# Residual graph layer: normalised nodes, leaky edge messages, mean aggregation

A Trainium2 kernel in raw Bass, and a series of changes to it. Each change is traced through the code, then its result is given.

The kernel normalises 3125 node rows, applies a ReLU, projects them and stores the projection in DRAM. It then walks 116 groups of up to seven 128-edge tiles. For each group the tensor engine forms the edge term in PSUM, the scalar engine copies it into `ring`, gpsimd gathers add projected source rows for up to six tiles (the `pick` matmuls add them for the seventh), the scalar engine multiplies by the leaky slope into `low_ps`, and the vector engine takes the maximum and splits the message into three bf16 parts. One-hot matmuls sum messages and counts per destination window into `sum_ps`, which the vector engine adds into `sums`; the last two groups, `LATE` and `LAST`, have their own tail, where `own_part` and `keep_u` also compute each node's own term through PSUM banks 2 and 3. Two slots in most per-group buffers and counting semaphores order the engines, and a final pass multiplies the sums by `w2b_sb`, scales by inverse degree and adds bias and residual.

## The inputs

The reference program's inputs, by name, type and shape:

~~~text
x: float32 [3125, 128]
src: int32 [103125]
dst: int32 [103125]
edge_attr_3: float32 [103125, 3]
L0_gnn_W1: float32 [128, 131]
L0_gnn_W2: float32 [128, 256]
L0_gnn_b2: float32 [128]
~~~

## The kernel

This version passes the check below.

~~~python
import numpy as np
P = 128
NODES, EDGES, EDIM = 3125, 103125, 3
F = 128
SLOPE, EPS = 0.01, 1e-5
TPG = 7
GROUP = TPG * P
GROUPS = -(-EDGES // GROUP)
DMA_TILES = TPG - 1
LAST_TILES = -(-(EDGES - (GROUPS - 1) * GROUP) // P)
assert LAST_TILES < TPG
LAST_STAGED = GROUPS + 1
KE = TPG * EDIM
PAIRS = ((0, 0), (0, 1), (0, 2), (1, 0), (1, 1), (2, 0))
KS = len(PAIRS) * KE
assert KS <= P
LOOPED = 2 * ((GROUPS - 5) // 2)
LATE, LAST = GROUPS - 2, GROUPS - 1
LATE_CUT = 4
LATE_PIECES = ((0, LATE_CUT), (LATE_CUT, TPG))
assert LATE_CUT * F == 512
TILES = -(-NODES // P)
FULL = NODES // P
REST = NODES - FULL * P
TPC = 5
CHUNKS = TILES // TPC
NPAD = TILES * P
WIN = 64
SHIFT = 6
assert NPAD >= NODES + 1 + WIN - 1
BANK = 512
SLOT_CREDIT = 2
def build(nc, x, src_cols, src_last, dst_cols, dst_rows, edge_rows, split_signs, w1a, w1b_rows, w2a, w2b, b2, proj, src_narrow, out):
    import concourse.bass as bass
    from concourse import mybir
    from contextlib import ExitStack
    fp32, bf16, i32, i16 = mybir.dt.float32, mybir.dt.bfloat16, mybir.dt.int32, mybir.dt.int16
    ALU, ACT, AX = mybir.AluOpType, mybir.ActivationFunctionType, mybir.AxisListType
    ds = bass.ds
    with ExitStack() as ctx:
        def sb(name, shape, dt=fp32):
            return ctx.enter_context(nc.sbuf_tensor(name, shape, dt))
        def sem(name):
            return ctx.enter_context(nc.semaphore(name))
        x_sb = sb("x_sb", [P, TILES, F])
        norm = sb("norm", [P, TILES, F])
        h_t = sb("h_t", [F, NPAD])
        p_sb = sb("p_sb", [P, TILES, F])
        u_sb = sb("u_sb", [P, TILES, F])
        stats = sb("stats", [P, TILES, 6])
        mv = sb("mv", [P, TILES, 2])
        std = sb("std", [P, TILES])
        rstd = sb("rstd", [P, TILES])
        eps = sb("eps", [P, 1])
        ident = sb("ident", [P, P])
        w1a_sb = sb("w1a_sb", [F, F])
        w2a_sb = sb("w2a_sb", [F, F])
        w2b_sb = sb("w2b_sb", [F, F])
        b2_all = sb("b2_all", [P, F])
        w_raw = sb("w_raw", [KS, TPG * F])
        w_rest = sb("w_rest", [KS, TPG * F])
        w_split = sb("w_split", [KS, TPG * F])
        signs = sb("signs", [KS, 4])
        src_sb = sb("src_sb", [P, (LAST_STAGED + 1) * TPG], i32)
        dst_i = sb("dst_i", [P, GROUPS * TPG], i32)
        dst_n = sb("dst_n", [P, GROUPS * TPG], i16)
        dst_g = sb("dst_g", [GROUPS, GROUP], i32)
        span = sb("span", [GROUPS, 2], i32)
        trips = sb("trips", [GROUPS, 2], i32)
        meta = sb("meta", [1, GROUPS, 2], i32)
        columns = sb("columns", [P, NPAD], i16)
        idx = sb("idx", [P, 2, TPG], i32)
        ring = sb("ring", [P, 2, TPG, F])
        e_raw = sb("e_raw", [KS, 2, P])
        e_rest = sb("e_rest", [KS, 2, P])
        e_split = sb("e_split", [KS, 2, P])
        t_sb = sb("t_sb", [P, 2, TPG, F])
        t_rest = sb("t_rest", [P, 2, TPG, F])
        t_low = sb("t_low", [P, 2, TPG, F], bf16)
        hot = sb("hot", [P, 2, TPG, WIN], bf16)
        hot_x = sb("hot_x", [P, TPG, WIN], bf16)
        ones_b = sb("ones_b", [P, P], bf16)
        sums = sb("sums", [F, 2, NPAD])
        last_i = sb("last_i", [GROUPS, P], i32)
        last_n = sb("last_n", [GROUPS, P], i16)
        src_all = sb("src_all", [P, 2, P], i16)
        node_of = sb("node_of", [P, TILES, P], i16)
        hot_t = sb("hot_t", [P, 2, TILES, P], bf16)
        p_parts = sb("p_parts", [P, TILES, 3, F], bf16)
        degree = sb("degree", [P, TILES])
        inv_degree = sb("inv_degree", [P, TILES])
        p_rest = norm
        res = norm
        def upper(a):
            return a.bitcast(bf16).rearrange("p (f h) -> p f h", h=2)[:, :, 1]
        ps = ctx.enter_context(nc.psum_tensor("ps", [P, 8, BANK], fp32))
        flat = ps[:, :, :].rearrange("p b c -> p (b c)")
        edge_ps = flat[:, 0:DMA_TILES * F]
        last_ps = [ps[:, 2, 0:F], ps[:, 3, 0:F]]
        sum_ps = [flat[:, 4 * BANK:4 * BANK + 2 * WIN], flat[:, 5 * BANK:5 * BANK + 2 * WIN]]
        sum_x = flat[:, 4 * BANK + 2 * P:4 * BANK + 2 * P + 2 * WIN]
        late_x = [flat[:, b * BANK + 3 * P:b * BANK + 3 * P + WIN] for b in (4, 5)]
        low_ps = flat[:, 6 * BANK:6 * BANK + TPG * F]
        count_ps = [ps[:, n, 0:WIN] for n in range(2)]
        count_x = [ps[:, n, WIN:2 * WIN] for n in range(2)]
        degree_cols = ps[:, 1, 4 * WIN:4 * WIN + TILES]
        wide = [flat[:, 2 * b * BANK:2 * b * BANK + TPC * P] for b in range(4)]
        x_in = [sem(f"x_in{c}") for c in range(CHUNKS)]
        rest_zero = sem("rest_zero")
        early, consts = sem("early"), sem("consts")
        w1_in, w2_in, b2_in = sem("w1_in"), sem("w2_in"), sem("b2_in")
        signs_in, w1b_in = sem("signs_in"), sem("w1b_in")
        w_resting, w_ready = sem("w_resting"), sem("w_ready")
        e_resting, split_ready = sem("e_resting"), sem("split_ready")
        src_in, dst_in, dstg_in = sem("src_in"), sem("dst_in"), sem("dstg_in")
        stats_done, mv_done, std_done, rstd_done = sem("stats_done"), sem("mv_done"), sem("std_done"), sem("rstd_done")
        norm_done, turned, h_done = sem("norm_done"), sem("turned"), sem("h_done")
        proj_ps, proj_sb, proj_out = sem("proj_ps"), sem("proj_sb"), sem("proj_out")
        u_ps, u_done, u_biased = sem("u_ps"), sem("u_done"), sem("u_biased")
        span_done, dif_done, trips_done, meta_in, dstf_done = (
            sem("span_done"), sem("dif_done"), sem("trips_done"), sem("meta_in"), sem("dstf_done"))
        narrow_in, narrowed, narrow_out = sem("narrow_in"), sem("narrowed"), sem("narrow_out")
        parts0, parts1, parts2 = sem("parts0"), sem("parts1"), sem("parts2")
        staged = sem("staged")
        pool_tick = sem("pool_tick")
        late_gathered = sem("late_gathered")
        gathered = [sem("gathered0"), sem("gathered1")]
        edge_in = [sem("edge_in0"), sem("edge_in1")]
        src_all_in = [sem("src_all_in0"), sem("src_all_in1")]
        edge_done, filled, picked, last_filled, hott_ready = (
            sem("edge_done"), sem("filled"), sem("picked"), sem("last_filled"), sem("hott_ready"))
        low_done, t_ready, rest_ready, parts_ready, hot_ready = (
            sem("low_done"), sem("t_ready"), sem("rest_ready"), sem("parts_ready"), sem("hot_ready"))
        sums_ready, summed = sem("sums_ready"), sem("summed")
        counts_ready, counted, all_counted = sem("counts_ready"), sem("counted"), sem("all_counted")
        xhot_ready, xsums_ready, xsummed = sem("xhot_ready"), sem("xsums_ready"), sem("xsummed")
        degree_ps, degree_done, inv_done = sem("degree_ps"), sem("degree_done"), sem("inv_done")
        fin_ps, fin_mean, fin_sum, fin_relu, out_done = sem("fin_ps"), sem("fin_mean"), sem("fin_sum"), sem("fin_relu"), sem("out_done")
        U_STEPS = -(-TILES // 4)
        U_BEFORE = 2
        U_EARLY = 2
        U_AFTER = 5
        U_MIDDLE = 3
        OUT_TILES = BANK // F
        OUT_STEPS = -(-TILES // OUT_TILES)
        assert OUT_STEPS == 7
        def out_tiles(n):
            return n * OUT_TILES, min((n + 1) * OUT_TILES, TILES)
        def out_ps(n):
            lo, hi = out_tiles(n)
            return ps[:, n, 0:(hi - lo) * F].rearrange("p (t f) -> p t f", f=F)
        def on_pool(n):
            return n in (0, 2)
        POOL_RESTS = 4
        rest1 = [sem(f"rest1_{c}") for c in range(CHUNKS)]
        def take_first_part(engine, c):
            tiles = slice(c * TPC, (c + 1) * TPC)
            engine.tensor_tensor(p_rest[:, tiles, :], p_sb[:, tiles, :], p_parts[:, tiles, 0, :], ALU.subtract).then_inc(rest1[c], 1)
        fin_done = [sem(f"fin_done{n}") for n in range(OUT_STEPS)]
        block = ctx.enter_context(nc.Block())
        proj_rows = proj.rearrange("(t p) f -> p t f", p=P)
        out_rows = out[0:FULL * P, :].rearrange("(t p) f -> p t f", p=P)
        x_rows = x[0:FULL * P, :].rearrange("(t p) f -> p t f", p=P)
        @block.sync
        def _(sp):
            for c in range(CHUNKS):
                t1 = min((c + 1) * TPC, FULL)
                sp.dma_start(x_sb[:, c * TPC:t1, :], x_rows[:, c * TPC:t1, :]).then_inc(x_in[c], 16)
            sp.wait_ge(rest_zero, 1)
            sp.dma_start(x_sb[0:REST, FULL, :], x[FULL * P:NODES, :]).then_inc(x_in[CHUNKS - 1], 16)
            sp.dma_start(last_i[:, :], src_last).then_inc(narrow_in, 16)
            sp.dma_start(signs[:, :], split_signs).then_inc(signs_in, 16)
            sp.dma_start(w_raw[:, :], w1b_rows).then_inc(w1b_in, 16)
            sp.dma_start(src_sb[:, :], src_cols).then_inc(src_in, 16)
            for s in range(2):
                sp.dma_start(e_raw[:, s, :], edge_rows[s]).then_inc(edge_in[s], 16)
            sp.dma_start(dst_g[:, :], dst_rows).then_inc(dstg_in, 16)
            sp.dma_start(dst_i[:, :], dst_cols).then_inc(dst_in, 16)
            sp.wait_ge(narrowed, 1)
            sp.dma_start(src_narrow, last_n[:, :]).then_inc(narrow_out, 16)
            sp.wait_ge(narrow_out, 16)
            def load_sources(g, s):
                sp.dma_start(src_all[:, s, :], src_narrow[ds(g, 1), :].to_broadcast([P, P])).then_inc(src_all_in[s], 16)
            load_sources(0, 0)
            load_sources(1, 1)
            for c in range(CHUNKS):
                sp.wait_ge(proj_sb, c + 1)
                sp.dma_start(proj_rows[:, c * TPC:(c + 1) * TPC, :], p_sb[:, c * TPC:(c + 1) * TPC, :]).then_inc(proj_out, 16)
            def load_edges(g, s):
                sp.wait_ge(split_ready, g - 1)
                sp.dma_start(e_raw[:, s, :], edge_rows[ds(g, 1)].rearrange("a k e -> (a k) e")).then_inc(edge_in[s], 16)
            def next_sources(g, s):
                sp.wait_ge(hott_ready, g - 1)
                load_sources(g, s)
            for g in (2, 3):
                load_edges(g, g % 2)
            next_sources(2, 0)
            load_edges(4, 0)
            next_sources(3, 1)
            with sp.Fori(1, LOOPED // 2 + 1) as i:
                for s in (1, 0):
                    load_edges(i * 2 + 4 - s, s)
                    next_sources(i * 2 + 3 - s, 1 - s)
            for g in range(LOOPED + 1, LATE - 2):
                load_edges(g + 4, g % 2)
                next_sources(g + 3, (g + 1) % 2)
            for n in (1, 0, 3, 4, 2, 5, 6):
                sp.wait_ge(fin_done[n], 1)
                lo, hi = out_tiles(n)
                if lo < FULL:
                    sp.dma_start(out_rows[:, lo:min(hi, FULL), :], res[:, lo:min(hi, FULL), :]).then_inc(out_done, 16)
            sp.dma_start(out[FULL * P:NODES, :], res[0:REST, FULL, :]).then_inc(out_done, 16)
            sp.wait_ge(out_done, 16 * (-(-FULL // OUT_TILES) + 1))
        @block.gpsimd
        def _(pool):
            nc.gpsimd.memset(x_sb[:, FULL, :], 0.0).then_inc(rest_zero, 1)
            nc.gpsimd.memset(eps[:, :], EPS).then_inc(early, 1)
            nc.gpsimd.memset(ident[:, :], 0.0).then_inc(early, 1)
            pool.wait_ge(early, 2)
            nc.gpsimd.affine_select(out=ident[:, :], in_=ident[:, :], compare_op=ALU.not_equal, fill=1.0,
                                    base=0, pattern=[[-1, P]], channel_multiplier=1).then_inc(early, 1)
            nc.gpsimd.iota(node_of[:, :, :], pattern=[[P, TILES], [0, P]], base=0, channel_multiplier=1,
                           allow_small_or_imprecise_dtypes=True).then_inc(consts, 1)
            nc.gpsimd.iota(columns[:, :], pattern=[[1, NPAD]], base=0, channel_multiplier=0,
                           allow_small_or_imprecise_dtypes=True).then_inc(consts, 1)
            nc.gpsimd.memset(ones_b[:, :], 1.0).then_inc(consts, 1)
            nc.gpsimd.memset(sums[:, :, :], 0.0).then_inc(consts, 1)
            for c in range(POOL_RESTS):
                pool.wait_ge(turned, c + 1)
                pool.wait_ge(proj_sb, c + 1)
                pool.wait_ge(parts0, c + 1)
                take_first_part(nc.gpsimd, c)
            pool.wait_ge(proj_out, 16 * CHUNKS)
            def gather(g, s, tiles=DMA_TILES, late=False):
                pool.wait_ge(staged, g + 1)
                pool.sem_inc(pool_tick, 1)
                pool.wait_ge(filled, g + 1)
                pool.sem_inc(pool_tick, 1)
                for t in range(tiles):
                    signal = late_gathered if late and t < LATE_CUT else gathered[s]
                    nc.gpsimd.indirect_dma_start(
                        ring[:, s, t, :], None, proj,
                        bass.IndirectOffsetOnAxis(ap=idx[:, s, t:t + 1], axis=0),
                        compute_op=ALU.add).then_inc(signal, 16)
            gather(0, 0)
            gather(1, 1)
            with pool.Fori(1, LOOPED // 2) as i:
                for s in range(2):
                    gather(i * 2 + s, s)
            for g in range(LOOPED, LAST):
                gather(g, g % 2, late=g == LATE)
            gather(LAST, LAST % 2, LAST_TILES)
            pool.wait_ge(b2_in, 16)
            for n in range(OUT_STEPS):
                lo, hi = out_tiles(n)
                pool.wait_ge(u_done, n + 1)
                nc.gpsimd.tensor_tensor(u_sb[:, lo:hi, :], u_sb[:, lo:hi, :],
                                        b2_all[:, :].unsqueeze(1).to_broadcast([P, hi - lo, F]), ALU.add).then_inc(u_biased, 1)
            for n in range(OUT_STEPS):
                if on_pool(n):
                    tiles = slice(*out_tiles(n))
                    pool.wait_ge(fin_sum, n + 1)
                    nc.gpsimd.tensor_scalar(res[:, tiles, :], u_sb[:, tiles, :], 0.0, None, ALU.max).then_inc(fin_relu, 1)
                    pool.wait_ge(fin_relu, n // 2 + 1)
                    nc.gpsimd.tensor_tensor(res[:, tiles, :], res[:, tiles, :], x_sb[:, tiles, :], ALU.add).then_inc(fin_done[n], 1)
        @block.scalar
        def _(act):
            def inverse_std(c):
                tiles = slice(c * TPC, (c + 1) * TPC)
                act.wait_ge(mv_done, c + 1)
                nc.scalar.activation(std[:, tiles], mv[:, tiles, 1], ACT.Sqrt, bias=eps[:, 0:1]).then_inc(std_done, 1)
            act.dma_start(w1a_sb[:, :], w1a).then_inc(w1_in, 16)
            act.wait_ge(early, 3)
            inverse_std(0)
            act.dma_start(w2a_sb[:, :], w2a).then_inc(w2_in, 16)
            act.dma_start(w2b_sb[:, :], w2b).then_inc(w2_in, 16)
            act.dma_start(b2_all[:, :], b2.to_broadcast([P, F])).then_inc(b2_in, 16)
            inverse_std(1)
            def transposed_relu(c):
                act.wait_ge(turned, c + 1)
                nc.scalar.activation(h_t[:, c * TPC * P:(c + 1) * TPC * P], wide[c % 2], ACT.Relu).then_inc(h_done, 1)
            def second_part(c):
                tiles = slice(c * TPC, (c + 1) * TPC)
                act.wait_ge(rest1[c], 1)
                nc.scalar.copy(p_parts[:, tiles, 1, :], p_rest[:, tiles, :]).then_inc(parts1, 1)
            transposed_relu(0)
            inverse_std(2)
            for c in range(CHUNKS):
                if c + 1 < CHUNKS:
                    transposed_relu(c + 1)
                if c + 3 < CHUNKS:
                    inverse_std(c + 3)
                tiles = slice(c * TPC, (c + 1) * TPC)
                projected = wide[2 + c % 2].rearrange("p (t f) -> p t f", f=F)
                act.wait_ge(proj_ps, c + 1)
                nc.scalar.copy(p_sb[:, tiles, :], projected).then_inc(proj_sb, 1)
                nc.scalar.copy(p_parts[:, tiles, 0, :], projected).then_inc(parts0, 1)
            def keep_u(n):
                k = min(4, TILES - 4 * n)
                act.wait_ge(u_ps, n + 1)
                nc.scalar.copy(u_sb[:, 4 * n:4 * n + k, :], ps[:, 2 + n % 2, 0:k * P].rearrange("p (t f) -> p t f", t=k)).then_inc(u_done, 1)
            def fill(g, s):
                act.wait_ge(edge_done, g + 1)
                nc.scalar.copy(ring[:, s, 0:DMA_TILES, :].rearrange("p t f -> p (t f)"), edge_ps).then_inc(filled, 1)
            def fill_last(g, s):
                act.wait_ge(picked, g + 1)
                nc.scalar.copy(ring[:, s, DMA_TILES, :], last_ps[s]).then_inc(last_filled, 1)
            def low(g, s, uses):
                act.wait_ge(last_filled, g + 1)
                act.wait_ge(gathered[s], uses * 16 * DMA_TILES)
                if not (isinstance(g, int) and g == 0):
                    act.wait_ge(t_ready, g)
                nc.scalar.mul(low_ps, ring[:, s].rearrange("p t f -> p (t f)"), SLOPE).then_inc(low_done, 1)
            def late_low(n):
                s, (lo, hi) = LATE % 2, LATE_PIECES[n]
                if n == 0:
                    act.wait_ge(late_gathered, 16 * LATE_CUT)
                else:
                    act.wait_ge(last_filled, LATE + 1)
                    act.wait_ge(gathered[s], LATE // 2 * 16 * DMA_TILES + 16 * (DMA_TILES - LATE_CUT))
                act.wait_ge(t_ready, LATE)
                nc.scalar.mul(low_ps[:, lo * F:hi * F], ring[:, s, lo:hi].rearrange("p t f -> p (t f)"), SLOPE).then_inc(low_done, 1)
            def last_low(g, s, uses):
                act.wait_ge(gathered[s], (uses - 1) * 16 * DMA_TILES + 16 * LAST_TILES)
                act.wait_ge(t_ready, g)
                nc.scalar.mul(low_ps[:, 0:LAST_TILES * F], ring[:, s, 0:LAST_TILES].rearrange("p t f -> p (t f)"),
                              SLOPE).then_inc(low_done, 1)
            def refill(g, s):
                act.wait_ge(t_ready, g - 1)
                fill(g, s)
            fill(0, 0)
            for c in range(CHUNKS):
                second_part(c)
            fill(1, 1)
            fill_last(0, 0)
            act.wait_ge(parts0, CHUNKS)
            low(0, 0, 1)
            act.wait_ge(trips_done, 2)
            act.dma_start(meta[:, :, :], trips[:, :]).then_inc(meta_in, 16)
            refill(2, 0)
            fill_last(1, 1)
            with act.Fori(0, LOOPED // 2) as i:
                low(i * 2 + 1, 1, i + 1)
                refill(i * 2 + 3, 1)
                fill_last(i * 2 + 2, 0)
                low(i * 2 + 2, 0, i + 2)
                refill(i * 2 + 4, 0)
                fill_last(i * 2 + 3, 1)
            for g in range(LOOPED + 1, LATE):
                low(g, g % 2, g // 2 + 1)
                if g + 1 == LATE:
                    fill_last(g + 1, (g + 1) % 2)
                refill(g + 2, g % 2)
                if g + 1 < LATE:
                    fill_last(g + 1, (g + 1) % 2)
            for n in range(U_BEFORE):
                keep_u(n)
            for n in range(len(LATE_PIECES)):
                late_low(n)
            for n in range(U_BEFORE, U_AFTER):
                keep_u(n)
            last_low(LAST, LAST % 2, LAST // 2 + 1)
            for n in range(U_AFTER, U_STEPS):
                keep_u(n)
            act.wait_ge(inv_done, 1)
            for n in range(OUT_STEPS):
                act.wait_ge(fin_ps, n + 1)
                for t in range(*out_tiles(n)):
                    part = out_ps(n)[:, t % OUT_TILES, :]
                    nc.scalar.mul(part, part, inv_degree[:, t:t + 1]).then_inc(fin_mean, 1)
        @block.vector
        def _(dve):
            def normalize(c):
                tiles = slice(c * TPC, (c + 1) * TPC)
                dve.wait_ge(std_done, c + 1)
                nc.vector.reciprocal(rstd[:, tiles], std[:, tiles]).then_inc(rstd_done, 1)
                dve.wait_ge(rstd_done, c + 1)
                for t in range(c * TPC, (c + 1) * TPC):
                    nc.vector.tensor_scalar(norm[:, t, :], x_sb[:, t, :], mv[:, t, 0:1], rstd[:, t:t + 1],
                                            ALU.subtract, ALU.mult).then_inc(norm_done, 1)
            for c in range(CHUNKS):
                dve.wait_ge(x_in[c], 32 if c == CHUNKS - 1 else 16)
                for t in range(c * TPC, (c + 1) * TPC):
                    nc.vector.bn_stats(stats[:, t, :], x_sb[:, t, :]).then_inc(stats_done, 1)
                dve.wait_ge(stats_done, (c + 1) * TPC)
                for t in range(c * TPC, (c + 1) * TPC):
                    last = nc.vector.bn_aggr(mv[:, t, :], stats[:, t, :])
                last.then_inc(mv_done, 1)
                if c >= 1:
                    normalize(c - 1)
                if c == 1:
                    dve.wait_ge(narrow_in, 16)
                    nc.vector.tensor_copy(last_n[:, :], last_i[:, :]).then_inc(narrowed, 1)
            normalize(CHUNKS - 1)
            def stage(g, s):
                nc.vector.tensor_copy(idx[:, s, :], src_sb[:, ds(g * TPG, TPG)]).then_inc(staged, 1)
            def split_w(step):
                before, after, done = ((w_raw, w_rest, w_resting), (w_rest, w_split, w_ready))[step]
                if step > 0:
                    dve.wait_ge(w_resting, 1)
                nc.vector.scalar_tensor_tensor(after[:, :], upper(before[:, :]), signs[:, 2 + step:3 + step], before[:, :],
                                               ALU.mult, ALU.add).then_inc(done, 1)
            def split_edges(g, s, uses, step):
                if step == 0:
                    dve.wait_ge(edge_in[s], uses * 16)
                    before, after, done = e_raw, e_rest, e_resting
                else:
                    dve.wait_ge(e_resting, g + 1)
                    before, after, done = e_rest, e_split, split_ready
                nc.vector.scalar_tensor_tensor(after[:, s, :], upper(before[:, s, :]), signs[:, step:step + 1], before[:, s, :],
                                               ALU.mult, ALU.add).then_inc(done, 1)
            dve.wait_ge(signs_in, 16)
            dve.wait_ge(w1b_in, 16)
            split_w(0)
            split_edges(0, 0, 1, 0)
            split_w(1)
            split_edges(0, 0, 1, 1)
            dve.wait_ge(src_in, 16)
            stage(0, 0)
            stage(1, 1)
            def rest_part(c):
                dve.wait_ge(turned, c + 1)
                dve.wait_ge(proj_sb, c + 1)
                dve.wait_ge(parts0, c + 1)
                take_first_part(nc.vector, c)
            def third_part(c):
                tiles = slice(c * TPC, (c + 1) * TPC)
                dve.wait_ge(parts1, c + 1)
                nc.vector.tensor_tensor(p_parts[:, tiles, 2, :], p_rest[:, tiles, :], p_parts[:, tiles, 1, :], ALU.subtract).then_inc(parts2, 1)
            def one_hot_sources(g, s, uses):
                dve.wait_ge(src_all_in[s], uses * 16)
                nc.vector.tensor_tensor(hot_t[:, s], src_all[:, s, :].unsqueeze(1).to_broadcast([P, TILES, P]),
                                        node_of[:, :, :], ALU.is_equal).then_inc(hott_ready, 1)
            dve.wait_ge(consts, 1)
            one_hot_sources(0, 0, 1)
            for c in range(POOL_RESTS, CHUNKS):
                rest_part(c)
            split_edges(1, 1, 1, 0)
            third_part(0)
            split_edges(1, 1, 1, 1)
            for c in range(1, CHUNKS):
                third_part(c)
            one_hot_sources(1, 1, 1)
            for g in (2, 3):
                dve.wait_ge(edge_done, g - 1)
                for step in range(2):
                    split_edges(g, g % 2, 2, step)
            dve.wait_ge(dstg_in, 16)
            nc.vector.tensor_reduce(trips[:, 0:1], dst_g[:, :], AX.X, ALU.min).then_inc(span_done, 1)
            nc.vector.tensor_reduce(span[:, 1:2], dst_g[:, :], AX.X, ALU.max).then_inc(span_done, 1)
            dve.wait_ge(span_done, 2)
            nc.vector.tensor_tensor(span[:, 0:1], span[:, 1:2], trips[:, 0:1], ALU.subtract).then_inc(dif_done, 1)
            dve.wait_ge(dif_done, 1)
            nc.vector.tensor_scalar(trips[:, 1:2], span[:, 0:1], SHIFT, None, ALU.logical_shift_right).then_inc(trips_done, 2)
            dve.wait_ge(dst_in, 16)
            nc.vector.tensor_copy(dst_n[:, :], dst_i[:, :]).then_inc(dstf_done, 1)
            def one_hot(dst, g, at):
                return nc.vector.tensor_tensor(
                    dst, dst_n[:, ds(g * TPG, TPG)].unsqueeze(2).to_broadcast([P, TPG, WIN]),
                    columns[:, ds(at, WIN)].unsqueeze(1).to_broadcast([P, TPG, WIN]), ALU.is_equal)
            def accumulate(source, at):
                part = sums[:, :, ds(at, WIN)]
                return nc.vector.tensor_tensor(part, part, source.rearrange("p (a w) -> p a w", a=2), ALU.add)
            def add_row(row, source, at):
                part = sums[:, row, ds(at, WIN)]
                return nc.vector.tensor_tensor(part, part, source, ALU.add)
            prev_reg = dve.alloc_register("prev_reg")
            base_reg = dve.alloc_register("base_reg")
            extra_reg = dve.alloc_register("extra_reg")
            at_reg = dve.alloc_register("at_reg")
            def leaky_parts(low_count, s, lo=0, hi=TPG, between=lambda step: None):
                msgs, whole, rest, least = (
                    a[:, s, lo:hi].rearrange("p t f -> p (t f)") for a in (ring, t_sb, t_rest, t_low))
                dve.wait_ge(low_done, low_count)
                nc.vector.tensor_tensor(whole, msgs, low_ps[:, lo * F:hi * F], ALU.max).then_inc(t_ready, 1)
                between(0)
                dve.wait_ge(t_ready, low_count)
                nc.vector.tensor_tensor(rest, whole, upper(whole), ALU.subtract).then_inc(rest_ready, 1)
                between(1)
                dve.wait_ge(rest_ready, low_count)
                nc.vector.tensor_tensor(least, rest, upper(rest), ALU.subtract).then_inc(parts_ready, 1)
            def windows_beyond(g):
                return dve.value_load(meta[0:1, ds(g, 1), 1], min_val=0, max_val=NODES >> SHIFT)
            def extra_windows(g, base, more, added, add):
                with dve.If(more > 0):
                    dve.reg_mov(at_reg, base)
                    with dve.Fori(0, more):
                        dve.reg_add(at_reg, at_reg, WIN)
                        at = dve.snap(at_reg, min_val=0, max_val=NODES)
                        dve.reg_add(extra_reg, extra_reg, 1)
                        extras = dve.snap(extra_reg)
                        one_hot(hot_x[:, :, :], g, at).then_inc(xhot_ready, 1)
                        dve.wait_ge(summed, added)
                        dve.wait_ge(xsums_ready, extras)
                        add(at).then_inc(xsummed, 1)
                        dve.wait_ge(xsummed, extras)
            def least_node(g):
                return dve.value_load(meta[0:1, ds(g, 1), 0], min_val=0, max_val=NODES)
            def prepare_next(g, s, uses, sources=True):
                following = least_node(g + 1)
                one_hot(hot[:, 1 - s], g + 1, following).then_inc(hot_ready, 1)
                dve.reg_mov(base_reg, following)
                if sources:
                    dve.wait_ge(picked, g + 2)
                    one_hot_sources(g + 3, 1 - s, uses)
            def group(g, s, uses, full=True):
                base = dve.snap(base_reg, min_val=0, max_val=NODES)
                more = windows_beyond(g)
                dve.wait_ge(sums_ready, g + SLOT_CREDIT - 1)
                def between(step):
                    if step == 0:
                        stage(g + 2, s)
                        if full:
                            dve.wait_ge(edge_done, g + 3)
                    if full:
                        split_edges(g + 4, s, uses[1], step)
                leaky_parts(g + 1, s, between=between)
                dve.wait_ge(sums_ready, g + SLOT_CREDIT)
                dve.wait_ge(summed, g + SLOT_CREDIT - 1)
                accumulate(sum_ps[1 - s], dve.snap(prev_reg, min_val=0, max_val=NODES)).then_inc(summed, 1)
                extra_windows(g, base, more, g + SLOT_CREDIT, lambda at: accumulate(sum_x, at))
                dve.reg_mov(prev_reg, base)
                prepare_next(g, s, uses[0], full)
            def before_parts(step):
                if step == 0:
                    stage(2, 0)
                    dve.wait_ge(picked, 1)
                    one_hot_sources(2, 0, 2)
                    dve.wait_ge(edge_done, 3)
                split_edges(4, 0, 3, step)
            leaky_parts(1, 0, between=before_parts)
            dve.wait_ge(dstf_done, 1)
            dve.wait_ge(meta_in, 16)
            dve.wait_ge(consts, 4)
            dve.sem_inc(summed, SLOT_CREDIT)
            base = least_node(0)
            one_hot(hot[:, 0], 0, base).then_inc(hot_ready, 1)
            dve.reg_mov(extra_reg, 0)
            extra_windows(0, base, windows_beyond(0), SLOT_CREDIT, lambda at: accumulate(sum_x, at))
            dve.reg_mov(prev_reg, base)
            prepare_next(0, 0, 2)
            with dve.Fori(0, LOOPED // 2) as i:
                group(i * 2 + 1, 1, (i + 3, i + 3))
                group(i * 2 + 2, 0, (i + 3, i + 4))
            ends = {g: (least_node(g), windows_beyond(g)) for g in (LATE, LAST)}
            for g in range(LOOPED + 1, LATE):
                group(g, g % 2, ((g + 3) // 2 + 1, (g + 4) // 2 + 1), full=g + 4 < GROUPS)
            dve.wait_ge(sums_ready, LATE + SLOT_CREDIT)
            dve.wait_ge(summed, LATE - 1 + SLOT_CREDIT)
            accumulate(sum_ps[LAST % 2], dve.snap(prev_reg, min_val=0, max_val=NODES)).then_inc(summed, 1)
            one_hot(hot[:, LAST % 2], LAST, ends[LAST][0]).then_inc(hot_ready, 1)
            dve.wait_ge(summed, LATE + SLOT_CREDIT)
            leaky_parts(LATE + 1, LATE % 2, *LATE_PIECES[0])
            for n, g in enumerate((LATE, LAST)):
                dve.wait_ge(counts_ready, n + 1)
                if n > 0:
                    dve.wait_ge(counted, n)
                add_row(1, count_ps[n], ends[g][0]).then_inc(counted, 1)
                dve.wait_ge(counted, n + 1)
                extra_windows(g, *ends[g], LATE + SLOT_CREDIT, lambda at: add_row(1, count_x[n], at))
            dve.sem_inc(all_counted, 1)
            leaky_parts(LATE + 2, LATE % 2, *LATE_PIECES[1])
            leaky_parts(LAST + 2, LAST % 2, 0, LAST_TILES)
            dve.wait_ge(degree_ps, 1)
            nc.vector.tensor_scalar(degree[:, :], degree_cols, 1.0, None, ALU.max).then_inc(degree_done, 1)
            dve.wait_ge(degree_done, 1)
            nc.vector.reciprocal(inv_degree[:, :], degree[:, :]).then_inc(inv_done, 1)
            for g in (LATE, LAST):
                extra_windows(g, *ends[g], g + SLOT_CREDIT, lambda at: add_row(0, late_x[g % 2], at))
                dve.wait_ge(sums_ready, g + 1 + SLOT_CREDIT)
                dve.wait_ge(summed, g + SLOT_CREDIT)
                add_row(0, sum_ps[g % 2][:, 0:WIN], ends[g][0]).then_inc(summed, 1)
            for n in range(OUT_STEPS + 1):
                if n > 0 and not on_pool(n - 1):
                    tiles = slice(*out_tiles(n - 1))
                    dve.wait_ge(fin_sum, n)
                    nc.vector.scalar_tensor_tensor(res[:, tiles, :], u_sb[:, tiles, :], 0.0, x_sb[:, tiles, :],
                                                   ALU.max, ALU.add).then_inc(fin_done[n - 1], 1)
                if n < OUT_STEPS:
                    whole = u_sb[:, slice(*out_tiles(n)), :]
                    dve.wait_ge(fin_mean, min((n + 1) * OUT_TILES, TILES))
                    dve.wait_ge(u_biased, n + 1)
                    nc.vector.tensor_tensor(whole, out_ps(n), whole, ALU.add).then_inc(fin_sum, 1)
        @block.tensor
        def _(pe):
            def turn(c):
                if c >= 2:
                    pe.wait_ge(h_done, c - 1)
                for j in range(TPC):
                    t = c * TPC + j
                    pe.wait_ge(norm_done, t + 1)
                    last = nc.tensor.transpose(wide[c % 2][:, j * P:(j + 1) * P], norm[:, t, :], ident[:, :])
                last.then_inc(turned, 1)
            pe.wait_ge(early, 3)
            turn(0)
            pe.wait_ge(w1_in, 16)
            for c in range(CHUNKS):
                if c + 1 < CHUNKS:
                    turn(c + 1)
                pe.wait_ge(h_done, c + 1)
                if c >= 2:
                    pe.wait_ge(proj_sb, c - 1)
                    pe.wait_ge(parts0, c - 1)
                for j in range(TPC):
                    t = c * TPC + j
                    last = nc.tensor.matmul(wide[2 + c % 2][:, j * P:(j + 1) * P], h_t[:, t * P:(t + 1) * P], w1a_sb[:, :],
                                            start=True, stop=True)
                last.then_inc(proj_ps, 1)
            def edge_part(s, whole=True):
                attributes, diag = upper(e_split[:, s, :]), upper(w_split[:, :])
                if whole:
                    nc.tensor.matmul(last_ps[s], attributes, diag[:, DMA_TILES * F:TPG * F], start=True, stop=False)
                for lo, hi in ((0, BANK), (BANK, DMA_TILES * F)):
                    last = nc.tensor.matmul(edge_ps[:, lo:hi], attributes, diag[:, lo:hi], start=True, stop=True)
                last.then_inc(edge_done, 1)
            def pick(s, arriving=False):
                for part in range(3):
                    if arriving:
                        pe.wait_ge((parts0, parts1, parts2)[part], CHUNKS)
                    for c in range(TILES):
                        last = nc.tensor.matmul(last_ps[s], hot_t[:, s, c, :], p_parts[:, c, part, :],
                                                start=False, stop=(c == TILES - 1 and part == 2))
                last.then_inc(picked, 1)
            def own_part(n):
                if n >= 2:
                    pe.wait_ge(u_done, n - 1)
                for j in range(min(4, TILES - 4 * n)):
                    t = 4 * n + j
                    last = nc.tensor.matmul(ps[:, 2 + n % 2, j * P:(j + 1) * P], h_t[:, t * P:(t + 1) * P], w2a_sb[:, :],
                                            start=True, stop=True)
                last.then_inc(u_ps, 1)
            pe.wait_ge(w_ready, 1)
            pe.wait_ge(split_ready, 1)
            edge_part(0)
            pe.wait_ge(split_ready, 2)
            pe.wait_ge(filled, 1)
            edge_part(1)
            pe.sem_inc(sums_ready, SLOT_CREDIT)
            pe.wait_ge(hott_ready, 1)
            pick(0, arriving=True)
            pe.wait_ge(filled, 2)
            pe.wait_ge(last_filled, 1)
            pe.wait_ge(split_ready, 3)
            edge_part(0)
            pe.wait_ge(hott_ready, 2)
            pick(1)
            pe.wait_ge(meta_in, 16)
            pe.wait_ge(parts0, CHUNKS)
            pe.wait_ge(consts, 3)
            def message_sums(dst, s, one_hots, lo=0, hi=TPG, tiles=TPG):
                for t in range(lo, hi):
                    parts = (upper(t_sb[:, s, t, :]), upper(t_rest[:, s, t, :]), t_low[:, s, t, :])
                    for n, part in enumerate(parts):
                        last = nc.tensor.matmul(dst[:, 0:WIN], part, one_hots[:, t, :],
                                                start=(t == 0 and n == 0), stop=(t == tiles - 1 and n == 2))
                return last
            def edge_counts(dst, one_hots, tiles=TPG):
                for t in range(tiles):
                    last = nc.tensor.matmul(dst, ones_b[:, :], one_hots[:, t, :], start=(t == 0), stop=(t == tiles - 1))
                return last
            def both(dst, s, one_hots):
                message_sums(dst, s, one_hots)
                return edge_counts(dst[:, WIN:2 * WIN], one_hots)
            extra_reg = pe.alloc_register("pe_extra_reg")
            pe.reg_mov(extra_reg, 0)
            def windows_beyond(g):
                return pe.value_load(meta[0:1, ds(g, 1), 1], min_val=0, max_val=NODES >> SHIFT)
            def extra_windows(more, products):
                with pe.If(more > 0):
                    with pe.Fori(0, more):
                        pe.reg_add(extra_reg, extra_reg, 1)
                        extras = pe.snap(extra_reg)
                        pe.wait_ge(xhot_ready, extras)
                        products().then_inc(xsums_ready, 1)
            def group(g, s):
                more = windows_beyond(g)
                pe.wait_ge(summed, g + SLOT_CREDIT - 1)
                pe.wait_ge(hot_ready, g + 1)
                pe.wait_ge(parts_ready, g + 1)
                both(sum_ps[s], s, hot[:, s]).then_inc(sums_ready, 1)
                extra_windows(more, lambda: both(sum_x, s, hot_x))
            def next_edges(g, s, whole=True):
                pe.wait_ge(filled, g)
                if whole:
                    pe.wait_ge(last_filled, g - 1)
                pe.wait_ge(split_ready, g + 1)
                edge_part(s, whole)
            def next_pick(g, s):
                pe.wait_ge(hott_ready, g + 1)
                pick(s)
            next_edges(3, 1)
            next_pick(2, 0)
            group(0, 0)
            with pe.Fori(0, LOOPED // 2) as i:
                for s in (1, 0):
                    next_edges(i * 2 + 5 - s, 1 - s)
                    next_pick(i * 2 + 4 - s, s)
                    group(i * 2 + 2 - s, s)
            more = {g: windows_beyond(g) for g in (LATE, LAST)}
            for g in range(LOOPED + 1, LATE - 1):
                next_edges(g + 3, (g + 1) % 2, whole=g + 3 < LAST)
                next_pick(g + 2, g % 2)
                group(g, g % 2)
            pe.wait_ge(last_filled, LAST)
            pe.wait_ge(w2_in, 32)
            for n in range(U_EARLY):
                own_part(n)
            group(LATE - 1, LAST % 2)
            for n in range(U_EARLY, U_MIDDLE):
                own_part(n)
            pe.wait_ge(filled, GROUPS)
            for n, (g, tiles) in enumerate(((LATE, TPG), (LAST, LAST_TILES))):
                pe.wait_ge(hot_ready, g + 1)
                edge_counts(count_ps[n], hot[:, g % 2], tiles).then_inc(counts_ready, 1)
                extra_windows(more[g], lambda: edge_counts(count_x[n], hot_x, tiles))
            for n in range(U_MIDDLE, U_AFTER):
                own_part(n)
            pe.wait_ge(all_counted, 1)
            for t in range(TILES):
                last = nc.tensor.transpose(degree_cols[:, t:t + 1], sums[0:1, 1, t * P:(t + 1) * P], ident[0:1, 0:1])
            last.then_inc(degree_ps, 1)
            steps = 0
            for g, pieces in ((LATE, LATE_PIECES), (LAST, ((0, LAST_TILES),))):
                s, tiles = g % 2, pieces[-1][1]
                for lo, hi in pieces:
                    steps += 1
                    pe.wait_ge(parts_ready, LATE + steps)
                    last = message_sums(sum_ps[s], s, hot[:, s], lo, hi, tiles)
                last.then_inc(sums_ready, 1)
                extra_windows(more[g], lambda: message_sums(late_x[s], s, hot_x, 0, tiles, tiles))
            for n in range(U_AFTER, U_STEPS):
                own_part(n)
            pe.wait_ge(summed, GROUPS + SLOT_CREDIT)
            pe.wait_ge(inv_done, 1)
            for n in range(OUT_STEPS):
                if n == 2:
                    pe.wait_ge(u_done, U_STEPS)
                for t in range(*out_tiles(n)):
                    last = nc.tensor.matmul(out_ps(n)[:, t % OUT_TILES, :], sums[:, 0, t * P:(t + 1) * P], w2b_sb[:, :],
                                            start=True, stop=True)
                last.then_inc(fin_ps, 1)
def kernel(x, src, dst, edge_attr_3, L0_gnn_W1, L0_gnn_W2, L0_gnn_b2):
    import concourse.bacc as bacc
    from concourse import mybir
    from concourse.bass_utils import run_bass_kernel_spmd
    x, src, dst, edge = (np.asarray(a) for a in (x, src, dst, edge_attr_3))
    w1, w2, b2 = (np.asarray(a) for a in (L0_gnn_W1, L0_gnn_W2, L0_gnn_b2))
    src_pad = np.zeros((LAST_STAGED + 1) * GROUP, src.dtype)
    src_pad[:EDGES] = src
    dst_pad = np.full(GROUPS * GROUP, NODES, dst.dtype)
    dst_pad[:EDGES] = dst
    edge_pad = np.zeros((GROUPS * GROUP, EDIM), edge.dtype)
    edge_pad[:EDGES] = edge
    edge_rows = edge_pad.reshape(GROUPS, TPG, P, EDIM).transpose(0, 1, 3, 2).reshape(GROUPS, KE, P)
    w1b_rows = np.zeros((KE, TPG * F), w1.dtype)
    for t in range(TPG):
        w1b_rows[t * EDIM:(t + 1) * EDIM, t * F:(t + 1) * F] = w1[:, F:].T
    signs = np.zeros((KS, 4), np.float32)
    for n, (e, w) in enumerate(PAIRS):
        signs[n * KE:(n + 1) * KE] = [-(e > 0), -(e > 1), -(w > 0), -(w > 1)]
    arrays = {
        "x": x,
        "src_cols": np.ascontiguousarray(src_pad.reshape(-1, P).T),
        "src_last": np.ascontiguousarray(src_pad[:GROUPS * GROUP].reshape(GROUPS, TPG, P)[:, TPG - 1]),
        "dst_cols": np.ascontiguousarray(dst_pad.reshape(-1, P).T),
        "dst_rows": dst_pad.reshape(GROUPS, GROUP),
        "edge_rows": np.tile(edge_rows, (1, len(PAIRS), 1)),
        "split_signs": signs,
        "w1a": np.ascontiguousarray(w1[:, :F].T),
        "w1b_rows": np.tile(w1b_rows, (len(PAIRS), 1)),
        "w2a": np.ascontiguousarray(w2[:, :F].T),
        "w2b": np.ascontiguousarray(w2[:, F:].T),
        "b2": b2.reshape(1, F),
    }
    nc = bacc.Bacc("TRN2", target_bir_lowering=False, num_devices=1)
    args = [nc.dram_tensor(k, a.shape, mybir.dt.from_np(a.dtype), kind="ExternalInput").ap() for k, a in arrays.items()]
    proj = nc.dram_tensor("proj", (NPAD, F), mybir.dt.float32, kind="Internal").ap()
    src_narrow = nc.dram_tensor("src_narrow", (GROUPS, P), mybir.dt.int16, kind="Internal").ap()
    out = nc.dram_tensor("out", (NODES, F), mybir.dt.float32, kind="ExternalOutput").ap()
    build(nc, *args, proj, src_narrow, out)
    result = run_bass_kernel_spmd(nc, [arrays], core_ids=[0])
    return result.results[0]["out"]
~~~

## The check

Each version is built for the chip and then run in the instruction-level simulator with its race detector on. The run must end, and the outputs must be finite and agree with the reference within bounds. A version can fail by a data race (a PSUM bank conflict among them), a semaphore race, a deadlock, NaN or inf, wrong values, a read of memory that it has not written, or a refusal by the build. The simulator fills memory that was never written with NaN and refuses most reads of bytes that still belong to an earlier tile.

## Change 1, to the kernel above

~~~diff
--- before.py
+++ after.py
@@ -139,7 +139,6 @@
         U_STEPS = -(-TILES // 4)
         U_BEFORE = 2
         U_EARLY = 2
-        U_AFTER = 5
         U_MIDDLE = 3
         OUT_TILES = BANK // F
         OUT_STEPS = -(-TILES // OUT_TILES)
@@ -357,11 +356,9 @@
                 keep_u(n)
             for n in range(len(LATE_PIECES)):
                 late_low(n)
-            for n in range(U_BEFORE, U_AFTER):
+            for n in range(U_BEFORE, U_STEPS):
                 keep_u(n)
             last_low(LAST, LAST % 2, LAST // 2 + 1)
-            for n in range(U_AFTER, U_STEPS):
-                keep_u(n)
             act.wait_ge(inv_done, 1)
             for n in range(OUT_STEPS):
                 act.wait_ge(fin_ps, n + 1)
@@ -550,7 +547,6 @@
             accumulate(sum_ps[LAST % 2], dve.snap(prev_reg, min_val=0, max_val=NODES)).then_inc(summed, 1)
             one_hot(hot[:, LAST % 2], LAST, ends[LAST][0]).then_inc(hot_ready, 1)
             dve.wait_ge(summed, LATE + SLOT_CREDIT)
-            leaky_parts(LATE + 1, LATE % 2, *LATE_PIECES[0])
             for n, g in enumerate((LATE, LAST)):
                 dve.wait_ge(counts_ready, n + 1)
                 if n > 0:
@@ -559,7 +555,8 @@
                 dve.wait_ge(counted, n + 1)
                 extra_windows(g, *ends[g], LATE + SLOT_CREDIT, lambda at: add_row(1, count_x[n], at))
             dve.sem_inc(all_counted, 1)
-            leaky_parts(LATE + 2, LATE % 2, *LATE_PIECES[1])
+            for n, (lo, hi) in enumerate(LATE_PIECES):
+                leaky_parts(LATE + 1 + n, LATE % 2, lo, hi)
             leaky_parts(LAST + 2, LAST % 2, 0, LAST_TILES)
             dve.wait_ge(degree_ps, 1)
             nc.vector.tensor_scalar(degree[:, :], degree_cols, 1.0, None, ALU.max).then_inc(degree_done, 1)
@@ -713,7 +710,7 @@
                 pe.wait_ge(hot_ready, g + 1)
                 edge_counts(count_ps[n], hot[:, g % 2], tiles).then_inc(counts_ready, 1)
                 extra_windows(more[g], lambda: edge_counts(count_x[n], hot_x, tiles))
-            for n in range(U_MIDDLE, U_AFTER):
+            for n in range(U_MIDDLE, U_STEPS):
                 own_part(n)
             pe.wait_ge(all_counted, 1)
             for t in range(TILES):
@@ -728,13 +725,9 @@
                     last = message_sums(sum_ps[s], s, hot[:, s], lo, hi, tiles)
                 last.then_inc(sums_ready, 1)
                 extra_windows(more[g], lambda: message_sums(late_x[s], s, hot_x, 0, tiles, tiles))
-            for n in range(U_AFTER, U_STEPS):
-                own_part(n)
             pe.wait_ge(summed, GROUPS + SLOT_CREDIT)
             pe.wait_ge(inv_done, 1)
             for n in range(OUT_STEPS):
-                if n == 2:
-                    pe.wait_ge(u_done, U_STEPS)
                 for t in range(*out_tiles(n)):
                     last = nc.tensor.matmul(out_ps(n)[:, t % OUT_TILES, :], sums[:, 0, t * P:(t + 1) * P], w2b_sb[:, :],
                                             start=True, stop=True)
~~~

The change drops `U_AFTER`, runs all remaining `own_part` and `keep_u` steps earlier, moves the first late `leaky_parts` behind the counts, and deletes the `u_done` wait before the output matmuls. Two things are to be checked: whether every `keep_u` read of PSUM banks 2 and 3 precedes their overwrite through `out_ps`, and whether the waits on `u_done`, `counts_ready`, `t_ready` and `low_done` form no cycle.

`own_part(n)` writes bank `2 + n % 2` and `keep_u(n)` reads it. All seven `keep_u` calls now stand before `last_low` on the scalar queue, which is strict FIFO (the Trainium skill, "PSUM — Partial Sum Buffer"). `last_low` lifts `low_done` to 117, `leaky_parts(LAST + 2, ...)` waits for that and lifts `parts_ready` to 117, and tensor waits for `LATE + steps` = 117 before its last `message_sums`. Every `out_ps` matmul follows, so banks 2 and 3 have been read.

The count loop needs `counts_ready` 1 and 2. Tensor issues those products after `own_part(2)`, whose `u_done` of 1 comes from `keep_u(0)`, ahead of `late_low`. Both `late_low` calls need `t_ready` 114, which groups 0 to 113 supply, and they lift `low_done` to 116. `keep_u(2)` to `keep_u(6)` then alternate with `own_part` calls that all precede the `all_counted` wait. The moved call waits for `low_done` 115 and raises `t_ready` to 115, the count `last_low` needs. Each wait is fed by earlier work, so there is no cycle.

Verdict: it passes the check.

Result: the version passed the check.

## Change 2, on top of change 1

~~~diff
--- before.py
+++ after.py
@@ -547,6 +547,7 @@
             accumulate(sum_ps[LAST % 2], dve.snap(prev_reg, min_val=0, max_val=NODES)).then_inc(summed, 1)
             one_hot(hot[:, LAST % 2], LAST, ends[LAST][0]).then_inc(hot_ready, 1)
             dve.wait_ge(summed, LATE + SLOT_CREDIT)
+            leaky_parts(LATE + 1, LATE % 2, *LATE_PIECES[0])
             for n, g in enumerate((LATE, LAST)):
                 dve.wait_ge(counts_ready, n + 1)
                 if n > 0:
@@ -555,8 +556,7 @@
                 dve.wait_ge(counted, n + 1)
                 extra_windows(g, *ends[g], LATE + SLOT_CREDIT, lambda at: add_row(1, count_x[n], at))
             dve.sem_inc(all_counted, 1)
-            for n, (lo, hi) in enumerate(LATE_PIECES):
-                leaky_parts(LATE + 1 + n, LATE % 2, lo, hi)
+            leaky_parts(LATE + 2, LATE % 2, *LATE_PIECES[1])
             leaky_parts(LAST + 2, LAST % 2, 0, LAST_TILES)
             dve.wait_ge(degree_ps, 1)
             nc.vector.tensor_scalar(degree[:, :], degree_cols, 1.0, None, ALU.max).then_inc(degree_done, 1)
~~~

The change moves the first late `leaky_parts` call ahead of the in-degree count loop and writes the second as a separate call after `all_counted`. Two things are to be checked: whether `low_done` can reach `LATE + 1` without anything that vector issues after that call, and whether `last_low` overwrites `low_ps` only after the vector engine has read the late values there.

Groups 0 to 113 leave `low_done` at 114, and `late_low(0)` adds the 115th. On the scalar queue it follows `keep_u(0)` and `keep_u(1)`, fed by `own_part(0)` and `own_part(1)`, which tensor issues before `group(LATE - 1, LAST % 2)`. It waits for `late_gathered` at 64 and `t_ready` at 114. The gathers need `staged` and `filled` at 115, given by vector's group 112 and by scalar's fill of group 114; group 113 gives the `t_ready`. All of that precedes the moved call. Tensor's count products need `hot_ready` 115 and 116, also raised before it, so the count loop behind the call can still finish.

`last_low` writes `low_ps[:, 0:LAST_TILES * F]`, 128 columns, after waiting for `t_ready` at `LAST` = 115. The 115th increment is attached to the moved call's `ALU.max`, which is the instruction that reads columns 0 to 511. The second call reads columns 512 to 895, the next bank, because `LATE_CUT * F == 512`. The late values in columns 0 to 127 are consumed before the overwrite, and `low_done` 116 and 117 follow in order.

Verdict: it passes the check.

Result: the version passed the check.

## Change 3, on top of change 2

~~~diff
--- before.py
+++ after.py
@@ -139,6 +139,7 @@
         U_STEPS = -(-TILES // 4)
         U_BEFORE = 2
         U_EARLY = 2
+        U_AFTER = 5
         U_MIDDLE = 3
         OUT_TILES = BANK // F
         OUT_STEPS = -(-TILES // OUT_TILES)
@@ -547,7 +548,6 @@
             accumulate(sum_ps[LAST % 2], dve.snap(prev_reg, min_val=0, max_val=NODES)).then_inc(summed, 1)
             one_hot(hot[:, LAST % 2], LAST, ends[LAST][0]).then_inc(hot_ready, 1)
             dve.wait_ge(summed, LATE + SLOT_CREDIT)
-            leaky_parts(LATE + 1, LATE % 2, *LATE_PIECES[0])
             for n, g in enumerate((LATE, LAST)):
                 dve.wait_ge(counts_ready, n + 1)
                 if n > 0:
~~~

The change defines the constant `U_AFTER` and removes the `leaky_parts` call on `LATE_PIECES[0]` that stood before the count loop. Two things are to be checked: whether tiles 0 to `LATE_CUT` of `t_sb`, `t_rest` and `t_low` hold the late group's parts when `message_sums` reads them, and whether `t_ready`, `rest_ready` and `parts_ready` reach every count later waited for.

Slot 0 of `t_sb`, `t_rest` and `t_low` was last filled whole by group 112, since group 113 uses slot 1. The remaining late call covers `LATE_PIECES[1]`, tiles 4 to 6. Tiles 0 to 3 still hold group 112's parts, wrong operands for `message_sums(sum_ps[s], s, hot[:, s], lo, hi, tiles)`. That read is not reached, because the counts stop the engines first.

Each `leaky_parts` call raises `t_ready`, `rest_ready` and `parts_ready` by one, so groups 0 to 113 leave each at 114. `leaky_parts(LATE + 2, LATE % 2, *LATE_PIECES[1])` finds `low_done` at 116 from the two `late_low` calls, and its `ALU.max` makes `t_ready` 115. Its next wait, `dve.wait_ge(t_ready, low_count)`, asks for 116. The next increment belongs to `leaky_parts(LAST + 2, ...)`, behind that wait in vector's own stream, so vector waits on itself.

`parts_ready` stays at 114 while tensor waits for `LATE + steps` = 115. `inv_done` is never raised for scalar, no output matmul runs, and sync waits for `fin_done[1]` without end.

Verdict: it deadlocks.

Result: the version deadlocked.

~~~text
DeadlockException: Deadlock detected!
simulate(): machine quiescent with 51 timeline(s) still parked — deadlock:
  core 0 I-138: parked on SemWait { wait: SyncWait { sync_type: semaphore, id: 185, ant_name: Some("fin_done1"), wait_mode: sem_ge_imm, wait_value: Some(1), wait_reg: None }, receive_overhead_ns: 0 }
  core 0 I-1500: parked on SemWait { wait: SyncWait { sync_type: semaphore, id: 159, ant_name: Some("t_ready"), wait_mode: sem_ge_imm, wait_value: Some(116), wait_reg: None }, receive_overhead_ns: 7 }
  core 0 I-1502: parked on DeviceAcquire { device: Engine { engine: DVE, component: WAIT_STAGE }, role: OTHER, parts: DeviceParts { mask: 65535, mode: 0 } }
  core 0 I-1504: parked on DeviceAcquire { device: Engine { engine: DVE, component: WAIT_STAGE }, role: OTHER, parts: DeviceParts { mask: 65535, mode: 0 } }
[cut]
~~~
